# A change to a kernel

A Trainium2 kernel in raw Bass. Each change is traced through the code before it is run; then its result is given, and at the end why.

## The inputs

The reference program's inputs, by name, type and shape:

~~~text
x: float32 [16, 256, 512]
ctx_1024: float32 [16, 256, 512]
g_xattn: float32 [1]
g_ffn: float32 [1]
L0_xattn_Wq: float32 [512, 512]
L0_xattn_Wkv: float32 [512, 1024]
L0_ffn_gate_w: float32 [512, 8]
L0_ffn_gate_b: float32 [8]
L0_ffn_w1: float32 [8, 512, 512]
L0_ffn_b1: float32 [8, 512]
L0_ffn_w2: float32 [8, 512, 512]
L0_ffn_b2: float32 [8, 512]
L0_ffn_w3: float32 [8, 512, 512]
L0_ffn_b3: float32 [8, 512]
~~~

## The kernel

This version passes the check below. Parts that the changes do not touch are left out, as marked.

~~~python
from contextlib import ExitStack
import numpy as np
import concourse.bass as bass
from concourse import mybir
F32 = mybir.dt.float32
F32R = mybir.dt.float32r
I32 = mybir.dt.int32
U32 = mybir.dt.uint32
BF16 = mybir.dt.bfloat16
ALU = mybir.AluOpType
ACT = mybir.ActivationFunctionType
AX_X = mybir.AxisListType.X
P = 128
B, S, D, E = 16, 256, 512, 8
TOK = B * S
TOPK = 2
DC = D // P
RC = S // P
TILE = 352
CHUNKS = [(a, min(P, TILE - a)) for a in range(0, TILE, P)]
TH = len(CHUNKS)
EXPERTS_OWN = (TH * D + DC * D + 3 * DC * TILE) * 4 + 224
TILES_MAX = -(-TOK // TILE)
NT_MIN = -(-TOK * TOPK // TILE)
NT = (TOK * TOPK + E * (TILE - 1)) // TILE
REGION = TILES_MAX * TILE
NSLOT = E * REGION
GLO = 32
EPS = 1e-5
SCALE = 1.0 / float(np.sqrt(D))
def need(eng, sem, value):
    if not isinstance(value, int) or value > 0:
        eng.wait_ge(sem, value)
def exists(m, count):
    return not isinstance(m, int) or 0 <= m < count
def pipeline(eng, body, first, loop_first, loop_end, end):
    assert (loop_end - loop_first) % 2 == 0
    for i in range(first, loop_first):
        body(i, i % 2)
    with eng.Fori(loop_first, loop_end - 1, 2) as i:
        body(i, loop_first % 2)
        body(i + 1, (loop_first + 1) % 2)
    for i in range(loop_end, end):
        body(i, i % 2)
WARM = 14
BATCHES = (-1, 3, B - 3, B - 1)
AHEAD = 4
QB = 32
NQ = P // QB
BY_BLOCKS = 4
KNOWN = B - 4
EARLY = 8
NSEND = 2 + B - KNOWN - 1
assert EARLY <= (KNOWN * S * TOPK - E * (TILE - 1)) // TILE and EARLY >= AHEAD + 2
def tile_pipeline(eng, body, tiles):
    with eng.Fori(2, tiles - AHEAD) as j:
        body(j, AHEAD + 1)
    for left in range(AHEAD, 0, -1):
        body(tiles - left, left)
def has_tile(ahead, left):
    return ahead < left
def flamingo_block(nc, x, x_t, ctx_t, g_xattn, g_ffn, wq_t, wk_t, wv, gate_w, gate_b,
                   w1, w2, w3, b1, b2, b3, out, xn2_dram, slot_tok, slot_w):
    x_v = x.rearrange("b (p c) d -> b p c d", p=P)
    out_v = out.rearrange("b (p c) d -> b p c d", p=P)
    xn2_v = xn2_dram.rearrange("(b p c) d -> b p c d", c=RC, p=P)
    slot_pair = nc.dram_tensor("slot_pair", (NSLOT, 2), U32).ap()
    rows_dram = nc.dram_tensor("rows_dram", (TILE, D), F32).ap()
    w_dram = [w1, w2, w3]
    W_IN = [16 * NQ, 16, 16]
    b_dram = [b1, b2, b3]
    with ExitStack() as ctx:
        def sem(name):
            return ctx.enter_context(nc.semaphore(name))
        def alloc(stack, name, shape, dt):
            return stack.enter_context(nc.sbuf_tensor(name, shape, dt))
        ident = alloc(ctx, "ident", [P, P], F32)
        tri = alloc(ctx, "tri", [P, P], F32)
        ident_half = alloc(ctx, "ident_half", [P, P], BF16)
        tri_half = alloc(ctx, "tri_half", [P, P], BF16)
        ones_half = alloc(ctx, "ones_half", [P, P], BF16)
        tg_attn = alloc(ctx, "tg_attn", [P, 1], F32)
        tg_ffn = alloc(ctx, "tg_ffn", [P, 1], F32)
# ... lines 84 to 94 left out
        table = alloc(ctx, "table", [P, NT, 2], I32)
# ... lines 96 to 181 left out
        with ExitStack() as ph:
# ... lines 183 to 192 left out
            alloc(ph, "xt_rest", [P, (3 * DC * S + RC * S - 2 * TILE - 2 * DC * TILE)], F32)
            xg = alloc(ph, "xg", [P, TH, D], F32)
            w_lo1 = alloc(ph, "w_lo1", [P, DC, D], F32R)
            h = alloc(ph, "h", [P, DC, TILE], F32)
            h_hi0 = alloc(ph, "h_hi0", [P, DC, TILE], F32R)
            h_lo0 = alloc(ph, "h_lo0", [P, DC, TILE], F32R)
            bias = [alloc(ph, f"bias{n}", [P, DC], F32) for n in range(3)]
            idx = alloc(ph, "idx", [P, TH, 2], U32)
            nb3 = alloc(ph, "nb3", [P, DC], F32)
            wsum = alloc(ph, "wsum", [P, 1], F32)
            acc = alloc(ph, "acc", [P, DC], F32)
            h_hi1 = alloc(ph, "h_hi1", [P, DC, TILE], F32R)
            h_lo1 = alloc(ph, "h_lo1", [P, DC, TILE], F32R)
            xq = alloc(ph, "xq", [P, TILE // QB, P], F32)
            et = alloc(ph, "et", [P, DC, TILE], F32)
            h_hi, h_lo = [h_hi0, h_hi1], [h_lo0, h_lo1]
            w_hi, w_lo = [w_hi0, w_hi1, w_hi2], [w_lo0, w_lo1, w_lo2]
        with ExitStack() as ph:
            vs_rest = alloc(ph, "vs_rest", [P, DC, E], F32)
            v3 = alloc(ph, "v3", [P, DC, 3, E], BF16)
            v_rows = alloc(ph, "v_rows", [P, 2, D], F32)
            v24 = alloc(ph, "v24", [3 * E, D], BF16)
        bank = [ctx.enter_context(nc.psum_tensor(f"bank{n}", [P, 512], F32)) for n in range(8)]
        bS = bank[0]
        bQ = [bank[1], bank[2]]
        bV = [bank[3], bank[4]]
        bG = [bank[5], bank[6]]
        bR = bank[7]
        bA = [bank[3], bank[4], bank[5], bank[6]]
        def layer_banks(n, m):
            first = {(0, 0): (0, 1, 2, 3), (0, 1): (4, 5, 6, 0), (1, 0): (0, 1, 2, 3),
                     (2, 0): (4, 5, 6, 0), (1, 1): (1, 2, 3, 7)}
            own = (0, 1, 2, 3) if n == 1 else (4, 5, 6, 7)
            return [bank[b] for b in (first.get((n, m), own) if isinstance(m, int) else own)]
        def row_banks(m):
            first = {0: (1, 2, 0), 1: (4, 5, 6), 2: (1, 2, 3)}
            return [bank[b] for b in (first.get(m, (0, 1, 2)) if isinstance(m, int) else (0, 1, 2))]
        first_qa = [bank[0], bank[1], bank[2], bank[7]]
        def gate_banks(m):
            return [bank[4], bank[5]] if isinstance(m, int) and m == B - 1 else bG
        R_LOGIT = bR[0:E, 0:S]
        R_LOGIT_LOW = bR[GLO:GLO + E, 0:S]
        R_IND = bR[0:3 * E, 0:S]
        R_PROB = bR[:, 256:256 + RC * E]
        R_RANK = bR[:, 288:288 + RC * E]
        R_TOT = bR[:, 304:304 + RC * E]
# ... lines 239 to 260 left out
        sc_done, nbias_ready, exp_done = sem("sc_done"), sem("nbias_ready"), sem("exp_done")
        tp_done, pt_his, pt_los = sem("tp_done"), sem("pt_his"), sem("pt_los")
        v_done, v_his, v_los = sem("v_done"), sem("v_his"), sem("v_los")
        pv_done, coef_ready, x2_done, xn2_out = sem("pv_done"), sem("coef_ready"), sem("x2_done"), sem("xn2_out")
        tg_done, gt_his, gt_los = sem("tg_done"), sem("gt_his"), sem("gt_los")
        gate_done, gmax_ready, gexp_done, probs_ready = sem("gate_done"), sem("gmax_ready"), sem("gexp_done"), sem("probs_ready")
        pt8_done, top_step, rank_done, slot_step = sem("pt8_done"), sem("top_step"), sem("rank_done"), sem("slot_step")
        pair_sent = [sem(f"pair_sent{n}") for n in range(NSEND)]
        v_acc = sem("v_acc")
        early_step, table_step = sem("early_step"), sem("table_step")
        w_in = [sem(f"w_in{n}") for n in range(3)]
        b_in = [sem(f"b_in{n}") for n in range(3)]
        w_his = [sem(f"w_his{n}") for n in range(3)]
        w_los = [sem(f"w_los{n}") for n in range(3)]
        idx_in, wb_in, gathered = sem("idx_in"), sem("wb_in"), sem("gathered")
        rows_out, xq_in, et_ready = sem("rows_out"), sem("xq_in"), sem("et_ready")
        te_done, et_his, et_los = sem("te_done"), sem("et_his"), sem("et_los")
        l_done = [sem(f"l_done{n}") for n in range(3)]
        relu_done = [sem(f"relu_done{n}") for n in range(2)]
        h_his = [sem(f"h_his{n}") for n in range(2)]
        h_los = [sem(f"h_los{n}") for n in range(2)]
        bn_step, gate_step = sem("bn_step"), sem("gate_step")
        tail_small, wsum_step, part_done = sem("tail_small"), sem("wsum_step"), sem("part_done")
        v_step, vt_done, v24_ready = sem("v_step"), sem("vt_done"), sem("v24_ready")
        last_done = sem("last_done")
        o_done, out_sent = sem("o_done"), sem("out_sent")
        res_dve, res_copied, res_pool = sem("res_dve"), sem("res_copied"), sem("res_pool")
        NTOP, NSTEP = 8, 9
        NEARLY, NTAB = 15, 20
        waited = {name: sem(f"waited_{name}") for name in ("sp", "act", "pool", "dve", "pe")}
        def buf(m, parity):
            return m - KNOWN + 1 if isinstance(m, int) and m > KNOWN else parity
        def sends_by_end(n):
            return sum(1 for m in range(B) if buf(m, m % 2) == n)
        def by_pool(n):
            return n >= 8 and n % 4 == 3
        def pool_rows(n):
            return sum(1 for i in range(n) if by_pool(i))
        def dve_rows(n):
            return n - pool_rows(n)
        def wait_alone(eng, name):
            eng.sem_inc(waited[name], 1)
        def tiles_in_use(eng):
            eng.wait_ge(table_step, NTAB)
            return eng.value_load(extra[0:1, 0:1], min_val=0, max_val=NT - NT_MIN) + NT_MIN
        def by_token(t):
            return t[:].rearrange("p k (q c) -> p k c q", c=RC)
        def by_row(t):
            return t[:].rearrange("p k (c q) -> p k c q", c=RC)
        block = ctx.enter_context(nc.Block())
        @block.sync
        def _(sp):
# ... lines 313 to 325 left out
            for n in range(2):
                sp.dma_start(zero_rows[n], zeros[:].bitcast(U32)).then_inc(s_zero_dma, 16)
            def store_xn2(m):
                need(sp, xn2_ready, RC * (m + 1))
                sp.dma_start(xn2_v[bass.ds(m, 1)].rearrange("a p c d -> p a c d"),
                             xn2[:].rearrange("p (a c) d -> p a c d", a=1)).then_inc(xn2_out, 16)
            def batch(b, parity):
                if exists(b + 1, B) and not (isinstance(b, int) and b + 1 == 0):
                    need(sp, c_los, b + 1)
                    sp.dma_start(c_raw[:], ctx_t[b + 1] if isinstance(b, int) else
                                 ctx_t[bass.ds(b + 1, 1)].rearrange("a p c s -> (a p) c s")).then_inc(c_in, 16)
                if exists(b + 3, B):
                    need(sp, x_in, (b + 3) * 16)
# ... lines 339 to 345 left out
                if exists(b + 2, B) and not (isinstance(b, int) and b + 2 == 0):
                    need(sp, xt_los, b + 2)
                    sp.dma_start(xt_raw[:], x_t[b + 2] if isinstance(b, int) else
                                 x_t[bass.ds(b + 2, 1)].rearrange("a p c s -> (a p) c s")).then_inc(xt_in, 16)
            batch(-2, 0)
            pipeline(sp, batch, *BATCHES)
            def load_w(n, m):
                need(sp, w_los[n], m)
                wait_alone(sp, "sp")
                e = sp.value_load(table[0:1, bass.ds(m, 1), 0:1], min_val=0, max_val=E - 1)
                def load():
                    if n > 0:
                        sp.dma_start(w_raw[n][:], w_dram[n][bass.ds(e, 1)].rearrange("a p c d -> (a p) c d")
                                     ).then_inc(w_in[n], 16)
                    else:
                        for q in range(NQ):
                            rows = w_dram[0][bass.ds(e, 1), :, q].rearrange("a (i k) d -> i (a k) d", k=DC)
                            sp.dma_start(w_raw[0][q * QB:(q + 1) * QB], rows).then_inc(w_in[0], 16)
                if isinstance(m, int) and m == 0:
                    load()
                    return
                previous = sp.value_load(table[0:1, bass.ds(m - 1, 1), 0:1], min_val=0, max_val=E - 1)
                with sp.If(e != previous):
                    load()
                with sp.Else():
                    sp.sem_inc(w_in[n], W_IN[n])
            def load_b(n, m):
                if n < 2:
                    need(sp, relu_done[n], DC * m)
                else:
                    need(sp, part_done, m)
                wait_alone(sp, "sp")
                e = sp.value_load(table[0:1, bass.ds(m, 1), 0:1], min_val=0, max_val=E - 1)
                sp.dma_start(bias[n][:], b_dram[n][bass.ds(e, 1)].rearrange("a p c -> (a p) c")
                             ).then_inc(b_in[n], 16)
            def load_idx(m):
                need(sp, gathered, 16 * TH * m)
                wait_alone(sp, "sp")
                r = sp.value_load(table[0:1, bass.ds(m, 1), 1:2], min_val=0, max_val=NSLOT - TILE)
                for c, (first, rows) in enumerate(CHUNKS):
                    sp.dma_start(idx[0:rows, c], slot_pair[bass.ds(r + first, rows)]).then_inc(idx_in, 16)
            def load_wb(m):
                need(sp, part_done, m)
                wait_alone(sp, "sp")
                r = sp.value_load(table[0:1, bass.ds(m, 1), 1:2], min_val=0, max_val=NSLOT - TILE)
                sp.dma_start(wb[:].rearrange("p n a -> p (n a)").bitcast(U32),
                             slot_pair[bass.ds(r, TILE)].rearrange("(o n) a -> o (n a)", o=1).broadcast_to([P, 2 * TILE])
                             ).then_inc(wb_in, 16)
            sp.wait_ge(early_step, NEARLY)
            for n in range(2):
                sp.wait_ge(pair_sent[n], 16 * RC * TOPK * KNOWN // 2)
            load_idx(0)
            sp.wait_ge(qa_done, 2 * B)
# ... lines 399 to 401 left out
                load_b(n, 0)
            load_idx(1)
            store_xn2(B - 2)
            sp.wait_ge(c_los, B)
            sp.wait_ge(v_done, RC * B)
            load_w(2, 0)
            load_w(0, 1)
            load_idx(2)
            store_xn2(B - 1)
            sp.wait_ge(pv_done, RC * B)
            load_wb(0)
            load_w(1, 1)
            load_b(0, 1)
            load_w(0, 2)
            load_idx(3)
            def store_rows(m):
                need(sp, gathered, 16 * TH * (m + 1))
                wait_alone(sp, "sp")
                need(sp, xq_in, 16 * NQ * (m - BY_BLOCKS))
                wait_alone(sp, "sp")
                full = TILE // P
                sp.dma_start(rows_dram[0:full * P].rearrange("(c p) d -> p c d", p=P), xg[:, 0:full]).then_inc(rows_out, 16)
                sp.dma_start(rows_dram[full * P:], xg[0:TILE - full * P, full]).then_inc(rows_out, 16)
            def load_quarters(m):
                need(sp, rows_out, 32 * (m - BY_BLOCKS + 1))
                wait_alone(sp, "sp")
                need(sp, et_ready, m - BY_BLOCKS)
                wait_alone(sp, "sp")
                for q in range(NQ):
                    rows = rows_dram[:, q * P:(q + 1) * P].rearrange("(g b) d -> b g d", b=QB)
                    sp.dma_start(xq[q * QB:(q + 1) * QB], rows).then_inc(xq_in, 16)
            def tile(j, left):
                if has_tile(1, left):
                    load_w(2, j + 1)
                    load_b(1, j + 1)
                if has_tile(2, left):
                    load_w(1, j + 2)
                    load_b(0, j + 2)
                by_blocks = not isinstance(j, int) or j + 3 >= BY_BLOCKS
                if has_tile(3, left) and by_blocks:
                    store_rows(j + 3)
                if has_tile(4, left):
                    load_idx(j + 4)
                if has_tile(3, left):
                    if by_blocks:
                        load_quarters(j + 3)
                    load_w(0, j + 3)
                if has_tile(1, left):
                    load_b(2, j + 1)
                    load_wb(j + 1)
            tile(0, AHEAD + 1)
            tile(1, AHEAD + 1)
            tiles = tiles_in_use(sp)
            for n in range(NSEND):
                sp.wait_ge(pair_sent[n], 16 * RC * TOPK * sends_by_end(n))
            tile_pipeline(sp, tile, tiles)
            for b in range(B):
                sp.wait_ge(res_dve, dve_rows(RC * (b + 1)))
                need(sp, res_pool, pool_rows(RC * (b + 1)))
                sp.dma_start(out_v[b], x_all[:, b]).then_inc(out_sent, 16)
            sp.wait_ge(out_sent, 16 * B)
        @block.gpsimd
        def _(pool):
# ... lines 465 to 480 left out
            def inverse_deviation(mv, rn, done, m):
                wait_alone(pool, "pool")
                pool.tensor_scalar(rn[:, 0, :], mv[:, :, 1], EPS, None, ALU.add).then_inc(done, 1)
                pool.wait_ge(done, 4 * m + 1)
                pool.tensor_tensor(rn[:, 1, :], rn[:, 0, :], mhalf[:], ALU.pow).then_inc(done, 1)
                pool.wait_ge(done, 4 * m + 2)
                wait_alone(pool, "pool")
            def norm1_scale(m):
                need(pool, ln1_stat, RC * (m + 1))
                need(pool, exp_done, RC * m)
                inverse_deviation(mv1, rn1, ln1_small, m)
                pool.tensor_scalar(rn1[:, 2, :], rn1[:, 1, :], SCALE, None, ALU.mult).then_inc(ln1_small, 1)
                pool.tensor_scalar(rn1[:, 3, :], rn1[:, 1, :], -SCALE, None, ALU.mult).then_inc(ln1_small, 1)
            def norm2_scale(m):
                need(pool, ln2_stat, RC * (m + 1))
                need(pool, xn2_ready, RC * m)
                inverse_deviation(mv2, rn2, ln2_small, m)
                pool.tensor_scalar(rn2[:, 2, :], mv2[:, :, 0], -1.0, None, ALU.mult).then_inc(ln2_small, 1)
                pool.wait_ge(ln2_small, 4 * m + 3)
                pool.tensor_tensor(rn2[:, 3, :], rn2[:, 2, :], rn2[:, 1, :], ALU.mult).then_inc(ln2_small, 1)
            def context_low(m):
                need(pool, c_his, m + 1)
                pool.tensor_tensor(c_lo[:], c_raw[:], c_hi[:].bitcast(F32), ALU.subtract).then_inc(c_los, 1)
            def send_pairs(m, parity):
                k = buf(m, parity)
                need(pool, slot_step, NSTEP * (m + 1))
                if isinstance(m, int) and m == 0:
                    pool.wait_ge(s_zero_dma, 32)
                wait_alone(pool, "pool")
                for n in range(RC * TOPK):
                    pool.indirect_dma_start(slot_pair, bass.IndirectOffsetOnAxis(ap=slot_u[:, k, n:n + 1], axis=0),
                                            pair[:, k, n], None).then_inc(pair_sent[k], 16)
            def batch(b, parity):
                if isinstance(b, int) and b == BATCHES[0]:
                    context_low(0)
                    norm1_scale(0)
                elif exists(b + 1, B):
                    norm1_scale(b + 1)
                    context_low(b + 1)
                if isinstance(b, int) and b == KNOWN + 2:
                    gather(0)
                if exists(b - 2, B):
                    send_pairs(b - 2, parity)
                if exists(b, B):
                    norm2_scale(b)
            def gather(m):
                need(pool, idx_in, 16 * TH * (m + 1))
                if isinstance(m, int) and m == 0:
                    pool.wait_ge(xn2_ready, RC * KNOWN + 1)
                if isinstance(m, int) and m <= BY_BLOCKS:
                    need(pool, te_done, TH * m)
                else:
                    need(pool, rows_out, 32 * (m - BY_BLOCKS))
                wait_alone(pool, "pool")
                rows = xn2_dram[0:KNOWN * S] if isinstance(m, int) and m < EARLY else xn2_dram
                for c, (_, n) in enumerate(CHUNKS):
                    pool.indirect_dma_start(xg[0:n, c], None, rows,
                                            bass.IndirectOffsetOnAxis(ap=idx[0:n, c, 0:1], axis=0)
                                            ).then_inc(gathered, 16)
            def h_low(n, m):
                if n == 1 and isinstance(m, int) and m == 0:
                    pool.wait_ge(gate_done, B)
                    pool.wait_ge(xn2_out, 16 * B)
                for k in range(2):
                    pool.wait_ge(h_his[n], 2 * m + k + 1)
                    pool.tensor_tensor(h_lo[n][:, 2 * k:2 * k + 2], h[:, 2 * k:2 * k + 2],
                                       h_hi[n][:, 2 * k:2 * k + 2].bitcast(F32), ALU.subtract).then_inc(h_los[n], 1)
            for n in range(DC):
                pool.wait_ge(s_wk_hi, n + 1)
                pool.tensor_tensor(wk_lo[:, n], wk_raw[:, n], wk_hi[:, n].bitcast(F32), ALU.subtract
                                   ).then_inc(s_wk_lo, 1)
            pipeline(pool, batch, *BATCHES)
            gather(1)
            send_pairs(B - 3, (B - 3) % 2)
            norm2_scale(B - 1)
            h_low(0, 0)
            gather(2)
            send_pairs(B - 2, (B - 2) % 2)
            h_low(1, 0)
            h_low(0, 1)
            gather(3)
            send_pairs(B - 1, (B - 1) % 2)
            h_low(1, 1)
            h_low(0, 2)
            gather(4)
            def tile(j, left):
                if has_tile(3, left):
                    gather(j + 3)
            tiles = tiles_in_use(pool)
            pool.wait_ge(xn2_out, 16 * B)
            tile_pipeline(pool, tile, tiles)
            for n in filter(by_pool, range(B * RC)):
                pool.wait_ge(res_copied, pool_rows(n + 1))
                row = x_all[:, n // RC, n % RC]
                pool.tensor_tensor(row, v_rows[:, (n // 4) % 2], row, ALU.add).then_inc(res_pool, 1)
        @block.scalar
        def _(act):
            def exp(m):
                need(act, nbias_ready, 2 * (m + 1))
                need(act, tp_done, m)
                for c in range(RC):
                    act.activation(pexp[:, c], bS[:, c * S:(c + 1) * S], ACT.Exp, bias=nbias[:, c:c + 1],
                                   scale=rn1[:, 2, c:c + 1], accum_out=ssum[:, c:c + 1]).then_inc(exp_done, 1)
            def xt_high(m):
                act.wait_ge(xt_in, 16 * (m + 1))
                need(act, qa_done, 2 * m)
                act.activation(by_row(xt_hi), by_token(xt_raw), ACT.Copy).then_inc(xt_his, 1)
            def v_high(m):
                need(act, pv_done, 2 * m)
                for k in range(RC):
                    need(act, v_done, 2 * m + k + 1)
                    act.activation(v_hi[:, k], bV[k][:], ACT.Copy).then_inc(v_his, 1)
            def context_high(m):
                need(act, c_in, 16 * (m + 1))
                need(act, v_done, 2 * m)
                act.activation(c_hi[:], c_raw[:], ACT.Copy).then_inc(c_his, 1)
            def pt_high(m):
                need(act, tp_done, m + 1)
                act.activation(pt_hi[:], bS[:].rearrange("p (c s) -> p c s", c=RC), ACT.Copy).then_inc(pt_his, 1)
            def gt_high(m):
                need(act, gate_done, m)
                for k in range(2):
                    need(act, tg_done, 2 * m + k + 1)
                    act.activation(gt_hi[:, 2 * k:2 * k + 2], gate_banks(m)[k][:].rearrange("p (c s) -> p c s", c=2),
                                   ACT.Copy).then_inc(gt_his, 1)
# ... lines 606 to 618 left out
            def gate_exp(m):
                need(act, gmax_ready, 2 * (m + 1))
                act.activation(gexp[:], logit[:], ACT.Exp, bias=gmax[:, 1:2], accum_out=gsum[:, 0:1]
                               ).then_inc(gexp_done, 1)
            def norm2(m):
                need(act, ln2_small, 4 * (m + 1))
                need(act, tg_done, 2 * m)
                need(act, xn2_out, 16 * m)
                for c in range(RC):
                    act.activation(xn2[:, c], x_all[:, bass.ds(m, 1), c].rearrange("p a d -> p (a d)"),
                                   ACT.Identity, bias=rn2[:, 3, c:c + 1], scale=rn2[:, 1, c:c + 1]
                                   ).then_inc(xn2_ready, 1)
# ... lines 631 to 667 left out
            def split_w(n, m):
                act.wait_ge(w_in[n], W_IN[n] * (m + 1))
                need(act, l_done[n], 2 * m)
                act.activation(w_hi[n][:], w_raw[n][:], ACT.Copy).then_inc(w_his[n], 1)
# ... lines 672 to 685 left out
            def relu(n, m):
                act.wait_ge(b_in[n], 16 * (m + 1))
                relu_half(n, m, 0)
                relu_half(n, m, 1)
            def et_high(m, chunks=range(TH)):
                need(act, l_done[0], 2 * m)
                if not isinstance(m, int):
                    act.wait_ge(et_ready, m - BY_BLOCKS + 1)
                    act.activation(et_hi[:], et[:], ACT.Copy).then_inc(et_his, TH)
                    return
                for c in chunks:
                    a, n = CHUNKS[c]
                    act.wait_ge(te_done, TH * m + c + 1)
                    act.activation(et_hi[:, :, a:a + n], row_banks(m)[c][:, 0:DC * n].rearrange("p (c s) -> p c s", c=DC),
                                   ACT.Copy).then_inc(et_his, 1)
# ... lines 701 to 724 left out
            def tile(j, left):
                if has_tile(0, left):
                    split_w(2, j)
                    relu(1, j)
                if has_tile(1, left):
                    split_w(1, j + 1)
                    relu(0, j + 1)
                if has_tile(2, left):
                    split_w(0, j + 2)
                    et_high(j + 2)
# ... lines 735 to 743 left out
        def _(dve):
# ... lines 745 to 757 left out
            def stats(src_batch, st, mv, done, step_sem_base):
                wait_alone(dve, "dve")
                for c in range(RC):
                    dve.bn_stats(st[:, c], x_all[:, bass.ds(src_batch, 1), c].rearrange("p a d -> p (a d)")
                                 ).then_inc(bn_step, 1)
                dve.wait_ge(bn_step, step_sem_base + RC)
                wait_alone(dve, "dve")
                for c in range(RC):
                    dve.bn_aggr(mv[:, c], st[:, c]).then_inc(done, 1)
            def low(dst, src, hi, done):
                dve.tensor_tensor(dst, src, hi.bitcast(F32), ALU.subtract).then_inc(done, 1)
            def two(bk):
                return bk[:].rearrange("p (c s) -> p c s", c=2)
            def exp_bias(m):
                need(dve, sc_done, m + 1)
                dve.tensor_reduce(smax[:], bS[:].rearrange("p (c s) -> p c s", c=RC), AX_X, ALU.max
                                  ).then_inc(nbias_ready, 1)
                dve.wait_ge(nbias_ready, 2 * m + 1)
                need(dve, ln1_small, 4 * (m + 1))
                dve.tensor_tensor(nbias[:], smax[:], rn1[:, 3, :], ALU.mult).then_inc(nbias_ready, 1)
            def norm1_stats(m):
                need(dve, x_in, 16 * (m + 1))
                need(dve, ln1_small, 4 * m)
                stats(m, st1, mv1, ln1_stat, bn_before(m, True))
            def xt_low(m):
                need(dve, xt_his, m + 1)
                low(by_row(xt_lo), by_token(xt_raw), by_row(xt_hi), xt_los)
            def v_pt_low(m):
                for k in range(RC):
                    need(dve, v_his, 2 * m + k + 1)
                    low(v_lo[:, k], bV[k][:], v_hi[:, k], v_los)
                need(dve, pt_his, m + 1)
                low(pt_lo[:], two(bS), pt_hi[:], pt_los)
            def gt_low(m):
                for k in range(2):
                    need(dve, gt_his, 2 * m + k + 1)
                    low(gt_lo[:, 2 * k:2 * k + 2], two(gate_banks(m)[k]), gt_hi[:, 2 * k:2 * k + 2], gt_los)
            def slots(m, parity):
                k = buf(m, parity)
                dve.wait_ge(rank_done, m + 1)
                dve.tensor_copy(ind24[:, bass.ds(m * S, S)], R_IND).then_inc(slot_step, 1)
                dve.tensor_tensor(base[:, 1], base[:, 0], R_TOT[:, 0:E], ALU.add).then_inc(slot_step, 1)
                dve.wait_ge(slot_step, NSTEP * m + 2)
                dve.tensor_tensor(full[:].rearrange("p c e -> p (c e)"), R_RANK,
                                  base[:].rearrange("p c e -> p (c e)"), ALU.add).then_inc(slot_step, 1)
                dve.wait_ge(slot_step, NSTEP * m + 3)
                dve.tensor_tensor(base[:, 0], base[:, 1], R_TOT[:, E:2 * E], ALU.add).then_inc(slot_step, 1)
                dve.tensor_tensor(prod[:], oh[:], full[:].unsqueeze(2).broadcast_to([P, RC, TOPK, E]), ALU.mult
                                  ).then_inc(slot_step, 1)
                dve.wait_ge(slot_step, NSTEP * m + 5)
                dve.tensor_reduce(pos[:], prod[:], AX_X, ALU.add).then_inc(slot_step, 1)
                dve.wait_ge(slot_step, NSTEP * m + 6)
                if k < 2:
# ... lines 811 to 816 left out
            def qa_low(m):
                if isinstance(m, int) and m == 0:
                    for n in range(DC):
                        dve.wait_ge(qa_his, n // 2 + 1)
                        rest = dve.tensor_tensor(qa_lo[:, n], first_qa[n][:, 0:S], qa_hi[:, n].bitcast(F32), ALU.subtract)
                        if n % 2 == 1:
                            rest.then_inc(qa_los, 1)
                    return
                for k in range(2):
                    need(dve, qa_his, 2 * m + k + 1)
                    low(qa_lo[:, 2 * k:2 * k + 2], two(bQ[k]), qa_hi[:, 2 * k:2 * k + 2], qa_los)
            def gate_softmax(m):
                need(dve, gate_done, m + 1)
                dve.tensor_scalar(logit_low[:], R_LOGIT_LOW, gb[:, 0:1], None, ALU.add).then_inc(gate_step, 1)
                dve.wait_ge(gate_step, 3 * m + 1)
                dve.tensor_tensor(logit[:], R_LOGIT, logit_low[:], ALU.add).then_inc(gate_step, 1)
                dve.wait_ge(gate_step, 3 * m + 2)
                dve.tensor_reduce(gmax[:, 0:1], logit[:], AX_X, ALU.max).then_inc(gmax_ready, 1)
                dve.wait_ge(gmax_ready, 2 * m + 1)
                dve.tensor_scalar(gmax[:, 1:2], gmax[:, 0:1], -1.0, None, ALU.mult).then_inc(gmax_ready, 1)
                dve.wait_ge(gexp_done, m + 1)
                dve.reciprocal(gsum[:, 1:2], gsum[:, 0:1]).then_inc(gate_step, 1)
                dve.wait_ge(gate_step, 3 * m + 3)
                dve.tensor_scalar(probs[:], gexp[:], gsum[:, 1:2], None, ALU.mult).then_inc(probs_ready, 1)
            def attended(m):
                need(dve, exp_done, RC * (m + 1))
                dve.reciprocal(rsum[:], ssum[:]).then_inc(coef_ready, 1)
                dve.wait_ge(coef_ready, 2 * m + 1)
                dve.tensor_scalar(coef[:], rsum[:], tg_attn[:, 0:1], None, ALU.mult).then_inc(coef_ready, 1)
                dve.wait_ge(coef_ready, 2 * m + 2)
                for c in range(RC):
                    row = x_all[:, bass.ds(m, 1), c].rearrange("p a d -> p (a d)")
                    need(dve, pv_done, 2 * m + c + 1)
                    dve.scalar_tensor_tensor(out=row, in0=bV[c][:], scalar=coef[:, c:c + 1], in1=row,
                                             op0=ALU.mult, op1=ALU.add).then_inc(x2_done, 1)
                dve.wait_ge(x2_done, 2 * m + 2)
                need(dve, ln2_small, 4 * m)
                stats(m, st2, mv2, ln2_stat, bn_before(m, False))
            def two_best(m):
# ... lines 856 to 873 left out
                dve.tensor_tensor(ind3[:], oh[:, :, 0].unsqueeze(2).broadcast_to([P, RC, 3, E]),
                                  oh[:, :, 1].unsqueeze(2).broadcast_to([P, RC, 3, E]), ALU.add).then_inc(top_step, 1)
            def batch(b, parity):
                if exists(b, B):
# ... lines 878 to 898 left out
            def link(ins, done, step):
                step[0] += 1
                ins.then_inc(done, 1)
                dve.wait_ge(done, step[0])
            def tile_list(do, first, n, passed):
                do(dve.tensor_tensor_scan(cum[:], onesE[:], ntile[:], 0.0, ALU.mult, ALU.add))
                do(dve.tensor_tensor(le[:, 0:n], cum[:, 0:E - 1].unsqueeze(1).broadcast_to([P, n, E - 1]),
                                     jidx[:, 0:n].unsqueeze(2).broadcast_to([P, n, E - 1]), ALU.is_le))
                do(dve.tensor_reduce(tile_e[:, first:first + n], le[:, 0:n], AX_X, ALU.add))
                do(dve.tensor_tensor(lep[:, 0:n], le[:, 0:n],
                                     passed.unsqueeze(1).broadcast_to([P, n, E - 1]), ALU.mult))
                do(dve.tensor_reduce(tile_prev[:, 0:n], lep[:, 0:n], AX_X, ALU.add))
                do(dve.tensor_tensor(row1[:, 0:n], jidx[:, 0:n], tile_prev[:, 0:n], ALU.subtract))
            def count_tiles(do, out, less):
                passed_k = le[:].rearrange("p n e -> p (n e)")[:, 0:E * TILES_MAX].rearrange("p (e k) -> p e k", e=E)
                do(dve.tensor_tensor(cnt[:], base[:, 0], ebase[:], ALU.subtract))
                do(dve.tensor_scalar(cnt_low[:], cnt[:], float(less), None, ALU.subtract))
                do(dve.tensor_tensor(passed_k, thr[:].unsqueeze(1).broadcast_to([P, E, TILES_MAX]),
                                     cnt_low[:].unsqueeze(2).broadcast_to([P, E, TILES_MAX]), ALU.is_le))
                do(dve.tensor_reduce(out, passed_k, AX_X, ALU.add))
            def write_table(do, first, n):
                rows = slice(first, first + n)
                do(dve.tensor_scalar(row2[:, 0:n], row1[:, 0:n], float(TILE), None, ALU.mult))
                do(dve.scalar_tensor_tensor(out=row3[:, 0:n], in0=tile_e[:, rows], scalar=float(REGION),
                                            in1=row2[:, 0:n], op0=ALU.mult, op1=ALU.add))
                do(dve.tensor_copy(table[:, rows, 0], tile_e[:, rows]))
                do(dve.tensor_copy(table[:, rows, 1], row3[:, 0:n]))
                do(dve.tensor_tensor(tile_onehot[:, :, rows], tile_e[:, rows].unsqueeze(1).broadcast_to([P, E, n]),
                                     iota_e[:].unsqueeze(2).broadcast_to([P, E, n]), ALU.is_equal))
            def early_table():
                step = [0]
                def do(ins):
                    link(ins, early_step, step)
                count_tiles(do, ntile[:], TILE)
                tile_list(do, 0, EARLY, ntile[:, 0:E - 1])
                write_table(do, 0, EARLY)
            def full_table():
                step = [0]
                def do(ins):
                    link(ins, table_step, step)
# ... lines 939 to 946 left out
            def bn_before(m, first_norm):
                if first_norm:
                    seconds = m - 1 if not isinstance(m, int) else max(0, m - 1)
                    return RC * (m + seconds)
                firsts = m + 2 if not isinstance(m, int) else min(B, m + 2)
                return RC * (m + firsts)
            def wq_minus_mean(n):
                dve.wait_ge(s_wq_in[n], 16)
                dve.tensor_reduce(wq_mean[:, n, 0:1], wq_raw[:, n], AX_X, ALU.add).then_inc(s_wq_sum, 1)
                dve.wait_ge(s_wq_sum, n + 1)
                dve.tensor_scalar(wq_mean[:, n, 1:2], wq_mean[:, n, 0:1], -1.0 / D, None, ALU.mult).then_inc(s_wq_mean, 1)
            for n in range(DC):
                wq_minus_mean(n)
# ... lines 960 to 962 left out
                                         ).then_inc(s_wq_lo, 1)
            xt_low(0)
            for n in range(DC):
                dve.wait_ge(a_his, n + 1)
                low(a_lo[:, n], bA[n][:], a_hi[:, n], a_los)
            dve.wait_ge(s_wv_hi, 1)
            low(wv_lo[:], wv_raw[:], wv_hi[:], s_wv_lo)
            dve.wait_ge(s_gw_hi, 1)
            low(gw[:, :, GLO:GLO + E], gw_raw[:], gw[:, :, 0:E], s_gw_lo)
            dve.wait_ge(s_tanh, 2)
            pipeline(dve, batch, *BATCHES)
            def w_low(n, m):
                dve.wait_ge(w_his[n], m + 1)
                low(w_lo[n][:], w_raw[n][:], w_hi[n][:], w_los[n])
            def transpose_blocks(m):
                dve.wait_ge(xq_in, 16 * NQ * (m - BY_BLOCKS + 1))
                need(dve, et_his, TH * m)
                dve.transpose(et[:].rearrange("p k (g b) -> p g k b", b=QB),
                              xq[:].rearrange("p g (i k) -> p g k i", k=DC)).then_inc(et_ready, 1)
            def et_low(m, chunks=range(TH)):
                if not isinstance(m, int):
                    dve.wait_ge(et_his, TH * (m + 1))
                    dve.tensor_tensor(et_lo[:], et[:], et_hi[:].bitcast(F32), ALU.subtract).then_inc(et_los, TH)
                    return
                for c in chunks:
                    a, n = CHUNKS[c]
                    dve.wait_ge(et_his, TH * m + c + 1)
                    low(et_lo[:, :, a:a + n], row_banks(m)[c][:, 0:DC * n].rearrange("p (c s) -> p c s", c=DC),
                        et_hi[:, :, a:a + n], et_los)
            def h_rest(n, m):
                for k in range(2):
                    dve.wait_ge(h_his[n], 2 * m + k + 1)
                    low(h_lo[n][:, 2 * k:2 * k + 2], h[:, 2 * k:2 * k + 2], h_hi[n][:, 2 * k:2 * k + 2], h_los[n])
            def weights_of(m):
                dve.wait_ge(b_in[2], 16 * (m + 1))
                dve.wait_ge(wb_in, 16 * (m + 1))
                dve.tensor_scalar(nb3[:], bias[2][:], -1.0, None, ALU.mult).then_inc(wsum_step, 1)
                dve.tensor_reduce(wsum[:], wb[:, :, 1], AX_X, ALU.add).then_inc(wsum_step, 1)
            def weighted_sum(m, last=False):
                dve.wait_ge(wsum_step, 2 * m + 2)
# ... lines 1003 to 1013 left out
                dve.scalar_tensor_tensor(out=part[:], in0=bias[2][:], scalar=wsum[:, 0:1], in1=acc[:],
                                         op0=ALU.mult, op1=ALU.add).then_inc(part_done, 1)
                dve.wait_ge(part_done, m + 1)
                dve.tensor_tensor(v_add[:], part[:].unsqueeze(1).broadcast_to([P, E, DC]),
                                  tile_onehot[:, :, bass.ds(m, 1)].broadcast_to([P, E, DC]), ALU.mult
                                  ).then_inc(v_acc, 1)
                dve.wait_ge(v_acc, 2 * m + 1)
                dve.tensor_tensor(v_sum[:], v_sum[:], v_add[:], ALU.add).then_inc(v_acc, 1)
            exp_bias(B - 1)
            two_best(B - 3)
# ... lines 1024 to 1053 left out
            def tile(j, left):
                if has_tile(0, left):
                    w_low(2, j)
                    h_rest(1, j)
                if has_tile(1, left):
                    w_low(1, j + 1)
                    h_rest(0, j + 1)
                if has_tile(2, left):
                    if not isinstance(j, int):
                        transpose_blocks(j + 2)
                weights_of(j)
                if has_tile(2, left):
                    w_low(0, j + 2)
                    et_low(j + 2)
                weighted_sum(j, last=(left == 1))
# ... lines 1069 to 1071 left out
            dve.wait_ge(v_acc, 2 * tiles)
            dve.tensor_scalar(v3[:, :, 0], v_all, tg_ffn[:, 0:1], None, ALU.mult).then_inc(v_step, 1)
            dve.wait_ge(v_step, 2)
            dve.scalar_tensor_tensor(out=vs_rest[:], in0=v_all, scalar=tg_ffn[:, 0:1], in1=v3[:, :, 0],
                                     op0=ALU.mult, op1=ALU.subtract).then_inc(v_step, 1)
            dve.wait_ge(v_step, 3)
            dve.tensor_copy(v3[:, :, 1], vs_rest[:]).then_inc(v_step, 1)
# ... lines 1079 to 1082 left out
            for n in range(B * RC):
                if not by_pool(n):
                    dve.wait_ge(o_done, n + 1)
                    row = x_all[:, n // RC, n % RC]
                    dve.tensor_tensor(row, bank[n % 8][:], row, ALU.add).then_inc(res_dve, 1)
        @block.tensor
        def _(pe):
            def split_product(out_ap, left, right, done=None):
                n = len(left[0])
                for i in range(n):
                    lh, ll, rh, rl = left[0][i], left[1][i], right[0][i], right[1][i]
                    pe.matmul(out_ap, lh, rh, start=(i == 0), stop=False)
                    pe.matmul(out_ap, lh, rl, start=False, stop=False)
                    last = pe.matmul(out_ap, ll, rh, start=False, stop=(i == n - 1))
                if done is not None:
                    last.then_inc(done, 1)
            def cols(hi, lo, a, width):
                return ([hi[:, c, a:a + width] for c in range(hi.shape[1])],
                        [lo[:, c, a:a + width] for c in range(lo.shape[1])])
            def transpose_rows(src, banks, done):
                for dc in range(DC):
                    for c in range(RC):
                        last = pe.transpose(banks[dc // 2][:, (dc % 2) * S + c * P:(dc % 2) * S + (c + 1) * P],
                                            src[:, c, dc * P:(dc + 1) * P], ident[:])
                    if dc % 2 == 1:
                        last.then_inc(done, 1)
# ... lines 1109 to 1127 left out
            def scores(m):
                need(pe, qa_los, 2 * (m + 1))
                need(pe, c_los, m + 1)
                need(pe, pt_los, m)
                for c in range(RC):
                    split_product(bS[:, c * S:(c + 1) * S], cols(qa_hi, qa_lo, c * P, P), cols(c_hi, c_lo, 0, S),
                                  sc_done if c == RC - 1 else None)
            def values(m, c):
                if isinstance(m, int) and m == 0:
                    pe.wait_ge(s_wv_lo, 1)
                    pe.wait_ge(c_los, 1)
                need(pe, x2_done, 2 * m)
                split_product(bV[c][:], cols(c_hi, c_lo, c * P, P), cols(wv_hi, wv_lo, 0, D), v_done)
            def values_with_ranks(m, c, ranked):
                need(pe, x2_done, 2 * m)
                for i in range(DC):
                    if i == DC // 2:
                        ranks(ranked)
                    ch, cl = c_hi[:, i, c * P:(c + 1) * P], c_lo[:, i, c * P:(c + 1) * P]
                    pe.matmul(bV[c][:], ch, wv_hi[:, i], start=(i == 0), stop=False)
                    pe.matmul(bV[c][:], ch, wv_lo[:, i], start=False, stop=False)
                    last = pe.matmul(bV[c][:], cl, wv_hi[:, i], start=False, stop=(i == DC - 1))
                last.then_inc(v_done, 1)
            def ranks(m):
                need(pe, top_step, NTOP * (m + 1))
                ind = ind3[:, :, 0]
                pe.matmul(R_RANK, tri_half[:], ind, start=True, stop=True)
                pe.matmul(R_TOT, ones_half[:], ind, start=True, stop=True)
                for c in range(RC):
                    last = pe.matmul(bR[0:3 * E, c * P:(c + 1) * P], ind3[:, c].rearrange("p r e -> p (r e)"),
                                     ident_half[:], start=True, stop=True)
                last.then_inc(rank_done, 1)
            def pt_transposes(m):
                need(pe, exp_done, RC * (m + 1))
                for k in range(RC):
                    for c in range(RC):
                        last = pe.transpose(bS[:, k * S + c * P:k * S + (c + 1) * P],
                                            pexp[:, c, k * P:(k + 1) * P], ident[:])
                last.then_inc(tp_done, 1)
            def xn2_transposes(m):
                need(pe, xn2_ready, RC * (m + 1))
                need(pe, gt_los, 2 * m)
                if isinstance(m, int) and m == B - 1:
                    need(pe, et_los, TH + 2)
                transpose_rows(xn2, gate_banks(m), tg_done)
# ... lines 1173 to 1201 left out
            def p_times_v(m):
                need(pe, pt_los, m + 1)
                need(pe, v_los, 2 * (m + 1))
                for c in range(RC):
                    split_product(bV[c][:], cols(pt_hi, pt_lo, c * P, P), cols(v_hi, v_lo, 0, D), pv_done)
            def gate_transposes(m):
                need(pe, probs_ready, m + 1)
                wait_alone(pe, "pe")
                for c in range(RC):
                    last = pe.transpose(R_PROB[:, c * E:(c + 1) * E], probs[:, c * P:(c + 1) * P],
                                        ident[0:E, 0:E])
                last.then_inc(pt8_done, 1)
# ... lines 1214 to 1236 left out
            def layer_half(n, m, k):
                src_hi, src_lo = (et_hi, et_lo) if n == 0 else (h_hi[n - 1], h_lo[n - 1])
                for oc in range(2 * k, 2 * k + 2):
                    split_product(layer_banks(n, m)[oc][:, 0:TILE],
                                  cols(w_hi[n], w_lo[n], oc * P, P), cols(src_hi, src_lo, 0, TILE),
                                  l_done[n] if oc % 2 == 1 else None)
# ... lines 1243 to 1280 left out
            def layer3_half(m, k):
                need(pe, w_los[2], m + 1)
                need(pe, h_los[1], 2 * (m + 1))
                need(pe, relu_done[0], DC * (m + 1) + (3 if k == 0 and isinstance(m, int) and m == 0 else 2 + 2 * k))
                layer_half(2, m, k)
# ... lines 1286 to 1342 left out
            def tile(j, left):
                if has_tile(0, left):
                    layer2_half(j, 0, left)
                    layer2_half(j, 1, left)
                if has_tile(1, left):
                    layer1_half(j + 1, 0)
                    layer1_half(j + 1, 1)
                if has_tile(2, left) and isinstance(j, int):
                    row_transposes(j + 2)
                if left == 1:
                    layer3_by_parts(j)
                else:
                    layer3_half(j, 0)
                    layer3_half(j, 1)
# ... lines 1357 to 1372 left out
def _chunks(a):
    lead = a.shape[:-2]
    a = a.reshape(*lead, a.shape[-2] // P, P, a.shape[-1])
    return np.ascontiguousarray(np.swapaxes(a, -3, -2))
def kernel(x, ctx_1024, g_xattn, g_ffn, L0_xattn_Wq, L0_xattn_Wkv, L0_ffn_gate_w, L0_ffn_gate_b,
# ... lines 1378 to 1400 left out
    args = [nc.dram_tensor(f"in_{k}", a.shape, F32, kind="ExternalInput").ap() for k, a in arrays.items()]
    out = nc.dram_tensor("out", (B, S, D), F32, kind="ExternalOutput").ap()
    xn2_dram = nc.dram_tensor("xn2_dram", (TOK, D), F32).ap()
    slot_tok = nc.dram_tensor("slot_tok", (NSLOT, 1), U32).ap()
    slot_w = nc.dram_tensor("slot_w", (NSLOT, 1), F32).ap()
# ... lines 1406 to 1409 left out
~~~

## The check

Each version is built for the chip and then run in the instruction-level simulator with its race detector on. The run must end, and the outputs must be finite and agree with the reference within bounds. A version can fail by a data race, a semaphore race, a deadlock, NaN or inf, wrong values, a read of memory that it has not written, or a refusal by the build. The simulator fills memory that was never written with NaN and refuses most reads of bytes that still belong to an earlier tile.

## Change 1, to the kernel above

~~~diff
--- before.py
+++ after.py
@@ -47,6 +47,7 @@
 AHEAD = 4
 QB = 32
 NQ = P // QB
+NG = TILE // QB
 BY_BLOCKS = 4
 KNOWN = B - 4
 EARLY = 8
@@ -65,7 +66,7 @@
     out_v = out.rearrange("b (p c) d -> b p c d", p=P)
     xn2_v = xn2_dram.rearrange("(b p c) d -> b p c d", c=RC, p=P)
     slot_pair = nc.dram_tensor("slot_pair", (NSLOT, 2), U32).ap()
-    rows_dram = nc.dram_tensor("rows_dram", (TILE, D), F32).ap()
+    xn2_quarters = xn2_dram.rearrange("t (q d) -> (t q) d", q=NQ)
     w_dram = [w1, w2, w3]
     W_IN = [16 * NQ, 16, 16]
     b_dram = [b1, b2, b3]
@@ -205,6 +206,9 @@
             h_lo1 = alloc(ph, "h_lo1", [P, DC, TILE], F32R)
             xq = alloc(ph, "xq", [P, TILE // QB, P], F32)
             et = alloc(ph, "et", [P, DC, TILE], F32)
+            idx_pair = alloc(ph, "idx_pair", [P, NG, 2], U32)
+            idx_quarter = alloc(ph, "idx_quarter", [P, NG], U32)
+            quarter = alloc(ph, "quarter", [P, 1], F32)
             h_hi, h_lo = [h_hi0, h_hi1], [h_lo0, h_lo1]
             w_hi, w_lo = [w_hi0, w_hi1, w_hi2], [w_lo0, w_lo1, w_lo2]
         with ExitStack() as ph:
@@ -273,7 +277,8 @@
         w_his = [sem(f"w_his{n}") for n in range(3)]
         w_los = [sem(f"w_los{n}") for n in range(3)]
         idx_in, wb_in, gathered = sem("idx_in"), sem("wb_in"), sem("gathered")
-        rows_out, xq_in, et_ready = sem("rows_out"), sem("xq_in"), sem("et_ready")
+        xq_in, et_ready = sem("xq_in"), sem("et_ready")
+        idx_pair_in, idx_quarters, quarter_set = sem("idx_pair_in"), sem("idx_quarters"), sem("quarter_set")
         te_done, et_his, et_los = sem("te_done"), sem("et_his"), sem("et_los")
         l_done = [sem(f"l_done{n}") for n in range(3)]
         relu_done = [sem(f"relu_done{n}") for n in range(2)]
@@ -414,22 +419,13 @@
             load_b(0, 1)
             load_w(0, 2)
             load_idx(3)
-            def store_rows(m):
-                need(sp, gathered, 16 * TH * (m + 1))
+            def load_idx_pairs(m):
+                need(sp, idx_quarters, m - BY_BLOCKS)
                 wait_alone(sp, "sp")
-                need(sp, xq_in, 16 * NQ * (m - BY_BLOCKS))
-                wait_alone(sp, "sp")
-                full = TILE // P
-                sp.dma_start(rows_dram[0:full * P].rearrange("(c p) d -> p c d", p=P), xg[:, 0:full]).then_inc(rows_out, 16)
-                sp.dma_start(rows_dram[full * P:], xg[0:TILE - full * P, full]).then_inc(rows_out, 16)
-            def load_quarters(m):
-                need(sp, rows_out, 32 * (m - BY_BLOCKS + 1))
-                wait_alone(sp, "sp")
-                need(sp, et_ready, m - BY_BLOCKS)
-                wait_alone(sp, "sp")
+                r = sp.value_load(table[0:1, bass.ds(m, 1), 1:2], min_val=0, max_val=NSLOT - TILE)
                 for q in range(NQ):
-                    rows = rows_dram[:, q * P:(q + 1) * P].rearrange("(g b) d -> b g d", b=QB)
-                    sp.dma_start(xq[q * QB:(q + 1) * QB], rows).then_inc(xq_in, 16)
+                    sp.dma_start(idx_pair[q * QB:(q + 1) * QB].rearrange("b g a -> b (g a)"),
+                                 slot_pair[bass.ds(r, TILE)].rearrange("(b g) a -> b (g a)", g=NG)).then_inc(idx_pair_in, 16)
             def tile(j, left):
                 if has_tile(1, left):
                     load_w(2, j + 1)
@@ -437,15 +433,10 @@
                 if has_tile(2, left):
                     load_w(1, j + 2)
                     load_b(0, j + 2)
-                by_blocks = not isinstance(j, int) or j + 3 >= BY_BLOCKS
-                if has_tile(3, left) and by_blocks:
-                    store_rows(j + 3)
+                if has_tile(3, left):
+                    load_w(0, j + 3)
                 if has_tile(4, left):
-                    load_idx(j + 4)
-                if has_tile(3, left):
-                    if by_blocks:
-                        load_quarters(j + 3)
-                    load_w(0, j + 3)
+                    load_idx_pairs(j + 4)
                 if has_tile(1, left):
                     load_b(2, j + 1)
                     load_wb(j + 1)
@@ -527,16 +518,27 @@
                 need(pool, idx_in, 16 * TH * (m + 1))
                 if isinstance(m, int) and m == 0:
                     pool.wait_ge(xn2_ready, RC * KNOWN + 1)
-                if isinstance(m, int) and m <= BY_BLOCKS:
-                    need(pool, te_done, TH * m)
-                else:
-                    need(pool, rows_out, 32 * (m - BY_BLOCKS))
+                need(pool, te_done, TH * m)
                 wait_alone(pool, "pool")
-                rows = xn2_dram[0:KNOWN * S] if isinstance(m, int) and m < EARLY else xn2_dram
+                rows = xn2_dram[0:KNOWN * S]
                 for c, (_, n) in enumerate(CHUNKS):
                     pool.indirect_dma_start(xg[0:n, c], None, rows,
                                             bass.IndirectOffsetOnAxis(ap=idx[0:n, c, 0:1], axis=0)
                                             ).then_inc(gathered, 16)
+            def gather_quarters(m):
+                pool.wait_ge(idx_pair_in, 16 * NQ * (m - BY_BLOCKS + 1))
+                wait_alone(pool, "pool")
+                need(pool, et_ready, m - BY_BLOCKS)
+                wait_alone(pool, "pool")
+                pool.tensor_scalar(idx_quarter[:], idx_pair[:, :, 0], float(NQ), quarter[:, 0:1], ALU.mult, ALU.add
+                                   ).then_inc(idx_quarters, 1)
+                pool.wait_ge(idx_quarters, m - BY_BLOCKS + 1)
+                wait_alone(pool, "pool")
+                rows = xn2_quarters[0:KNOWN * S * NQ] if isinstance(m, int) else xn2_quarters
+                for g in range(NG):
+                    pool.indirect_dma_start(xq[:, g], None, rows,
+                                            bass.IndirectOffsetOnAxis(ap=idx_quarter[:, g:g + 1], axis=0)
+                                            ).then_inc(xq_in, 16)
             def h_low(n, m):
                 if n == 1 and isinstance(m, int) and m == 0:
                     pool.wait_ge(gate_done, B)
@@ -562,10 +564,14 @@
             send_pairs(B - 1, (B - 1) % 2)
             h_low(1, 1)
             h_low(0, 2)
-            gather(4)
+            pool.wait_ge(h_los[0], 2 * 3)
+            for q in range(NQ):
+                pool.memset(quarter[q * QB:(q + 1) * QB], float(q)).then_inc(quarter_set, 1)
+                pool.wait_ge(quarter_set, q + 1)
+            gather_quarters(BY_BLOCKS)
             def tile(j, left):
                 if has_tile(3, left):
-                    gather(j + 3)
+                    gather_quarters(j + 3)
             tiles = tiles_in_use(pool)
             pool.wait_ge(xn2_out, 16 * B)
             tile_pipeline(pool, tile, tiles)
@@ -975,9 +981,9 @@
                 dve.wait_ge(w_his[n], m + 1)
                 low(w_lo[n][:], w_raw[n][:], w_hi[n][:], w_los[n])
             def transpose_blocks(m):
-                dve.wait_ge(xq_in, 16 * NQ * (m - BY_BLOCKS + 1))
+                dve.wait_ge(xq_in, 16 * NG * (m - BY_BLOCKS + 1))
                 need(dve, et_his, TH * m)
-                dve.transpose(et[:].rearrange("p k (g b) -> p g k b", b=QB),
+                dve.transpose(et[:].rearrange("p k (b g) -> p g k b", b=QB),
                               xq[:].rearrange("p g (i k) -> p g k i", k=DC)).then_inc(et_ready, 1)
             def et_low(m, chunks=range(TH)):
                 if not isinstance(m, int):
~~~

### Trace

1. The hunks in order.
 - `NG = TILE // QB` is 352/32 = 11.
 - `rows_dram` is dropped. `xn2_quarters` is `xn2_dram` seen as (16384, 128).
 - New SBUF: `idx_pair` [P,11,2] U32, `idx_quarter` [P,11] U32, `quarter` [P,1] F32, all placed after `et`.
 - `rows_out` goes. `idx_pair_in`, `idx_quarters` and `quarter_set` come.
 - SP: `store_rows` and `load_quarters` go, `load_idx_pairs` comes. In `tile`, `load_w(0, j+3)` now precedes `load_idx_pairs(j+4)`.
 - Pool: `gather` drops its `rows_out` wait and keeps the `te_done` wait and known rows. `gather_quarters` fills `xq` directly. `quarter` is memset.
 - DVE: `transpose_blocks` waits for `16 * NG` per tile and writes `et` as `(b g)`.

2. Which tiles go where? SP calls `load_idx(0)` to `load_idx(3)`, and pool calls `gather(0)` to `gather(3)`. `load_idx_pairs` covers 4 in `tile(0)`, 5 in `tile(1)`, 6 at j=2, and tiles-1 at j=tiles-5. With left=4, `has_tile(4, 4)` is false. On pool, `gather_quarters(4)` stands before the loop, j=2 gives 5, and left=4 gives tiles-1. DVE runs the loop form `transpose_blocks(j + 2)` from j=2, so 4 to tiles-1. The three sets agree.

3. Are the counts equal? `load_idx_pairs` issues 4 DMAs, so 64 per tile. The wait is `16 * NQ * (m - BY_BLOCKS + 1)`: 64 at m=4 and 128 at m=5. `gather_quarters` issues 11 indirect DMAs, so 176 on `xq_in`. DVE waits for 176 at m=4 and 352 at m=5. Each wait is the full total for one tile. Can increments of two tiles mix? Pairs for m+1 are issued only after `idx_quarters` reaches m-3, which follows pool's wait for the pairs of m. The gathers for m+1 need `et_ready` at m-3, which follows DVE's full `xq_in` wait for m. No partial total is shared.

4. Is the data right? Partition q*32+b of `idx_pair` receives slots b*11 to b*11+10 from `"(b g) a -> b (g a)"`: 22 contiguous words at each end. `idx_quarter` is 4*token + q. Its greatest value is 16383, exact in the fp32 arithmetic. Row 4t+q of `xn2_quarters` is xn2[t, 128q:128q+128]. So `xq[q*32+b, g, i*4+k]` holds feature 128q+4i+k of slot 11b+g.

5. Does the new transpose order fit that? Input blocks over (b, i) at fixed (g, k) go to `et[q*32+i, k, 11b+g]`, since the view is `"p k (b g) -> p g k b"`. For b=31, g=10 the column is 351, the last. Weights use `"a (i k) d -> i (a k) d"` per quarter, so their row q*32+i, chunk k, is the same feature. `wb` is in slot order, which the columns now match too. The output's inner step becomes 11 elements. The input already had inner step 4, and the output keeps three free dims. This is a legal element step along the partition.

6. Can `idx_pair` be overwritten while being read? The load for m waits `need(sp, idx_quarters, m - BY_BLOCKS)`. The tensor_scalar for m-1 brings it to exactly m-4. At m=4 there is no earlier reader. Closed.

7. Can `idx_quarter` be overwritten while the indirect DMAs of m-1 use it? The wait `need(pool, et_ready, m - BY_BLOCKS)` stands before the tensor_scalar. At m=5 it needs one transpose, which started only after `xq_in` reached 176, hence all 11 DMAs landed. The same wait protects `xq` from its reader.

8. Is each new operand written first? `quarter` is memset on four blocks of 32 partitions, each followed by a `quarter_set` wait, the last at 4. The new tensor_scalar output is waited on through `idx_quarters` before the DMAs read it. That covers the GpSimd hazard the Trainium skill's GPSIMD reference describes, where consecutive Pool instructions are no barrier between cores. All operands are in SBUF, with an immediate and one [P,1] fp32 scalar.

9. Are the DRAM rows ready? For tile 4 only `xn2_quarters[0:KNOWN * S * NQ]` is read. Pool earlier waits `xn2_out` at `16 * B` in `h_low(1, 0)`, so all rows have landed. Tile 4 is below EARLY=8, so its slots belong to the early table, and SP waited on `pair_sent` for known batches before any index load. Tile 5 is loaded in `tile(1)` from the early table too. Tiles 6 onwards load after the waits on every `pair_sent`. The full view, used from tile 5, follows `pool.wait_ge(xn2_out, 16 * B)`.

10. Can the reordered SP queue deadlock? In `tile(0)` SP needs `w_los[0]` at 3 before the pairs of 4. Pool's `h_low(0, 2)` needs layer 1 of tile 2, which also uses these weights, so nothing waits back on pool's quarter gather. In `tile(1)` SP needs `w_los[0]` at 4, whose `load_w(0, 3)` was in `tile(0)`. Then it needs `idx_quarters` at 1, from `gather_quarters(4)`, fed by `tile(0)`. At j=2 SP needs `w_los[0]` at 5. DVE gives it in tile 2 after `transpose_blocks(4)` and `weights_of(2)`, and both inputs were issued in SP's `tile(0)` and `tile(1)`. A middle trip j=10 needs `w_low(0, 12)` after `transpose_blocks(12)`, whose pairs were issued at j=8 and gather at pool j=9. The last pairs, tiles-1, need `idx_quarters` at tiles-5, given by the gather of tiles-2. No cycle appears in the printed code. The DVE code for tiles 0 and 1 is partly left out.

11. Removed waits: `rows_out` guarded `rows_dram` and `xg`. `rows_dram` is gone, and `xg` is gathered only up to tile 3, guarded by `te_done` at 3m. `gather(4)` is gone with its reader.

12. Could first writes of `xq` or the new buffers hit bytes of the attention phase still in use? `xq` is now first written earlier, but pool has passed `h_his[0]` at 6 and `h_los[0]` at 6, so PE has done layer 1 of tile 2. `idx_pair_in` adds SP's waits on `w_los`, `relu_done[0]` at 8 and `relu_done[1]` at 4. Which attention buffers share those bytes is in lines left out. With 32-byte rounding (the 224 in `EXPERTS_OWN` fits that), growth is 96+64+32 = 192 bytes. The total cannot be formed.

13. Weighing: no printed line gives a fault. The riskiest new access is the gather's reuse of `xq` and `idx_quarter`, closed by `need(pool, et_ready, m - BY_BLOCKS)`. What remains is the unseen overlay beneath `xq` and the new buffers (a possible race), then space. The forecast is a pass.

Verdict before the run: it passes the check (chance of passing: 71 in 100).

### Result

The version passed the check. It also gave the right result on a Trainium2 chip.

## Why change 1 passed

A near version failed with a data race:

~~~text
RaceCondition: Single-core race (core 0)
WRITE(idx_quarter) without proper synchronization with prior op READ(idx_quarter) that updates xq_in to 16, but this WRITE only waited on xq_in >= 0.
Prior Instruction I-2139 :  PL DMACopy out=[dt.float32@xq_set:[[1408, 128], [1, 128]]] in=[dt.float32@xn2_dram_set:[[128, 12288], [1, 128]], dt.uint32@idx_quarter_set:[[11, 128], [1, 1]], R[Pool_last_index_2137]] queue=qPoolDynamic mode=Copy oob_is_err=True cce_op=AluOpType.bypass single_packet=False ant_dge_precooked=False  update:S[xq_in]+=16
[cut]
~~~

From that version to this one:

~~~diff
--- before.py
+++ after.py
@@ -529,9 +529,9 @@
                 pool.wait_ge(idx_pair_in, 16 * NQ * (m - BY_BLOCKS + 1))
                 wait_alone(pool, "pool")
+                need(pool, et_ready, m - BY_BLOCKS)
+                wait_alone(pool, "pool")
                 pool.tensor_scalar(idx_quarter[:], idx_pair[:, :, 0], float(NQ), quarter[:, 0:1], ALU.mult, ALU.add
                                    ).then_inc(idx_quarters, 1)
                 pool.wait_ge(idx_quarters, m - BY_BLOCKS + 1)
-                wait_alone(pool, "pool")
-                need(pool, et_ready, m - BY_BLOCKS)
                 wait_alone(pool, "pool")
                 rows = xn2_quarters[0:KNOWN * S * NQ] if isinstance(m, int) else xn2_quarters
~~~

The easiest place to break is the reuse of `idx_quarter`, one buffer for all tiles: the 11 indirect DMAs of a tile read it, and the next tile's `pool.tensor_scalar(idx_quarter[:], ...)` overwrites it.

`need(pool, et_ready, m - BY_BLOCKS)` now stands before that write. At m=5 it needs 1. DVE gives it from a transpose that first waits for `xq_in` at 16 * 11 = 176, the full total of tile 4's DMAs. So every index read has ended.

The near version placed the same wait after the `tensor_scalar`. It protected `xq` there, but not `idx_quarter`. `idx_pair_in` and the old `idx_quarters` count say nothing about those DMAs. The message names I-2139, which reads `idx_quarter` and takes `xq_in` to 16, so it is the first gather. Its source bound 12288 = 12 * 256 * 4 is the integer-m view, hence tile 4. The write waited only on `xq_in >= 0`; it is likely tile 5's `tensor_scalar`, since the message gives no id for it.

The deciding rule is that a compute instruction may not overwrite what a DMA reads until that DMA's completion is known, here through a wait that implies its full count. The message applies it, and the Trainium skill's DMA page makes the full semaphore count the sign of completion.

The trace in hindsight. The forecast was right. Step 7 decided it: it asked about the exact overwrite that the near version's message names and closed it with the `et_ready` wait at m=5, through 176 on `xq_in`. Recounted: 64 and 176 per tile, greatest index 16383, last column 351, growth 96 + 64 + 32 = 192 bytes.

Step 12 rested on left-out lines for the overlay under `xq` and the new buffers, and inferred the rounding from 224. Step 10 rested on partly unseen DVE code for tiles 0 and 1. The result settles the space and deadlock doubts for this version, and the simulator reported no race over those bytes.

To carry over. When a change adds a computed index buffer that is read by indirect DMAs and reused per tile, check that a wait implying the full completion of the previous tile's DMAs stands before the instruction that rewrites the indices, not merely before the next DMAs.
